# A change to a kernel

A Trainium2 kernel in raw Bass. Each change is traced through the code before it is run; then its result is given, and at the end why.

## The inputs

From the reference program:

~~~python
kernel_name = 'mk_adaln_d1_jaxref_r4_c97d4c'
~~~

The reference program's inputs, by name, type and shape:

~~~text
L0_attn_x: float32 [2, 2048, 256]
L0_attn_rms_mix_w: float32 [256]
L0_attn_rms_ffn_w: float32 [256]
L0_attn_Wg: float32 [256, 256]
L0_attn_bg: float32 [256]
L0_attn_Wv: float32 [256, 256]
L0_attn_bv: float32 [256]
L0_attn_Wd: float32 [256, 256]
L0_attn_bd: float32 [256]
L0_attn_W_gate: float32 [768, 256]
L0_attn_W_up: float32 [768, 256]
L0_attn_W_out: float32 [256, 768]
L0_ffn_router_w: float32 [256, 8]
L0_ffn_w1: float32 [8, 256, 704]
L0_ffn_v1: float32 [8, 256, 704]
L0_ffn_w2: float32 [8, 704, 256]
L0_ffn_bias: float32 [256]
L0_c: float32 [2, 256]
L0_wmod: float32 [256, 1536]
~~~

## The kernel

This version passes the check below. Parts that the changes do not touch are left out, as marked.

~~~python
from contextlib import ExitStack
import numpy as np
import concourse.bass as bass
from concourse import mybir
P = 128
B, S, D = 2, 2048, 256
T = B * S
KD = D // P
BLK = 512
TPB = BLK // P
NBLK = T // BLK
FA = 768
KFA = FA // P
E, F, TOPK = 8, 704, 2
KF = -(-F // P)
F_LAST = F - (KF - 1) * P
# ... lines 17 to 21 left out
EARLY = TOPK * EARLY_BLOCKS * BLK // E // P
EARLY_ROWS = EARLY * P
MOE_TILES = EARLY + (TOPK * T - EARLY_ROWS + E * (P - 1)) // P
SLOTS = 4
W13, W2 = KD * 2 * F, KF * D
EXPW = W13 + W2
RAW_SLOT = EXPW + 2 * KFA * (BLK + D) + 4 * KD * FA
# ... lines 29 to 34 left out
C_ID, C_TRI, C_IOTA, C_OFF, C_TOK, C_PAD = 0, P, 2 * P, 2 * P + TPB * E, 2 * P + TPB * E + E, 2 * P + TPB * E + E + B * TPB
# ... lines 36 to 57 left out
def bank_plan(step, banks):
    order = [(kind, r + o, k) for r in range(-2, NBLK) for kind, o, k in step if on(r + o)]
    order.insert(order.index(("gu", 0, 0)), order.pop(order.index(("gvd", 1, 5))))
    order += RING_TAIL
    return {u: (n % banks, order[n - banks] if n >= banks else None) for n, u in enumerate(order)}
def tp_bank(kind, q, c):
    return 0 if (kind, q) == ("h2", NBLK - 1) else c
def transpose_plan(step):
    order = [(kind, r + o, c) for r in range(-2, NBLK) for kind, o, c in step if on(r + o)]
# ... lines 67 to 87 left out
def adaln_moe_kernel(nc, x, gvd_t, gu_t, out_t, vecs, cond_t, wmod, bias, router, w13, w2, consts, out):
# ... lines 89 to 94 left out
    def at(name, shape, dt, offset=None):
        size = int(np.prod(shape[1:])) * (2 if dt == BF16 else 4)
        if offset is None:
# ... lines 98 to 100 left out
    with ctx:
        def sem(name):
            return ctx.enter_context(nc.semaphore(name))
# ... lines 104 to 107 left out
        gates = at("gates", [P, B, 2, D], F32)
# ... lines 109 to 111 left out
        scatter_mark, g_mark = at("scatter_mark", [P, 1], F32), at("g_mark", [P, 1], F32)
        place[0] = base
        gvd_raw = at("gvd_raw", [P, KD, 3 * D], F32)
        assert place[0] <= base + EXPW * 4
        place[0] = base + EXPW * 4
        hid_at = place[0]
        hid_hi, hid_lo = (at(f"hid_{s}", [P, KFA, BLK], F32R) for s in ("hi", "lo"))
        out_hi, out_lo = (at(f"out_{s}", [P, KFA, D], F32R) for s in ("hi", "lo"))
        assert base + 3 * EXPW * 4 <= place[0]
# ... lines 121 to 125 left out
        gu_hi, gu_lo = (at(f"gu_{s}", [P, KD, 2 * FA], F32R) for s in ("hi", "lo"))
# ... lines 127 to 129 left out
        hid_moe = at("hid_moe", [P, KF * P], F32)
        hidT_hi, hidT_lo = at("hidT_hi", [P, KF, P], F32R), at("hidT_lo", [P, KF - 1, P], F32R)
        y_moe = at("y_moe", [P, SLOTS, 2, D], F32)
# ... lines 133 to 135 left out
        gvd_hi, gvd_lo = (at(f"gvd_{s}", [P, KD, 3 * D], F32R) for s in ("hi", "lo"))
        xnT_hi, xnT_lo = (at(f"xnT_{s}", [P, KD, BLK], F32R) for s in ("hi", "lo"))
# ... lines 138 to 140 left out
        sg_sb = at("sg_sb", [P, KD, BLK], F32)
        tv_sb = at("tv_sb", [P, KD, BLK], F32)
        dec_sb = at("dec_sb", [P, KD, BLK], F32)
# ... lines 144 to 148 left out
        place[0] = raw_1 + EXPW * 4
        x_moe = at("x_moe", [P, SLOTS, ROW], F32)
        xT_moe_hi, xT_moe_lo = (at(f"xT_moe_{s}", [P, 2, KD, P], F32R) for s in ("hi", "lo"))
        gate_moe = at("gate_moe", [P, SLOTS, 4], F32)
        tok_moe = at("tok_moe", [P, SLOTS, 1], I32)
# ... lines 154 to 166 left out
        W_SLOT = (place[0] - base) // 4 - EXPW
        raw = at("raw", [P, RAW_SLOT + EXPW], F32, base)
        split = at("split", [P, W_SLOT + 2 * EXPW], F32R, base + EXPW * 4)
        def w_moe_hi(e, o, size):
            return split[:, bass.ds((e & 1) * W_SLOT + o, size)]
        def w_moe_lo(e, o, size):
            return split[:, bass.ds((e & 1) * W_SLOT + (EXPW + o), size)]
        assert base + (W_SLOT + 3 * EXPW) * 4 <= rest_at
        place[0] = rest_at
        xn2T_hi, xn2T_lo = (at(f"xn2T_{s}", [P, KD, BLK], F32R) for s in ("hi", "lo"))
# ... lines 177 to 181 left out
        sig_sb = at("sig_sb", [P, 2, BLK], F32)
        hf_sb = at("hf_sb", [P, 2, BLK], F32)
        rows = at("rows", [P, 2, TPB, ROW], F32)
        ct_rep = at("ct_rep", [P, KD * B, P], F32, place[0])
        hT_sb = at("hT_sb", [P, KD, BLK], F32)
# ... lines 187 to 218 left out
        top = at("top", [P, TPB, E], F32)
# ... lines 220 to 241 left out
        ident = cn[:, C_ID:C_ID + P]
        ps = ctx.enter_context(nc.psum_tensor("ps", [P, 8, BLK], F32))
# ... lines 244 to 256 left out
        w_hi, w_lo = ([sem(f"{n}_{part}") for n in ("gvd_w", "gu_w", "out_w")] for part in ("hi", "lo"))
        rows_copied = sem("rows_copied")
        raw_loaded, LOAD = sem("raw_loaded"), 16 * (2 + P // F_LAST)
# ... lines 260 to 287 left out
        we_hi, w13_lo, w2_lo, y_mm = sem("we_hi"), sem("w13_lo"), sem("w2_lo"), sem("y_mm")
# ... lines 289 to 291 left out
        def wait_bank(eng, kind, q, k):
            last = ring[kind, q, k][1]
            if last is None:
# ... lines 295 to 301 left out
        def wait_transpose(eng, kind, q, c):
            last = turns[kind, q, c]
            if last is not None:
                kind_before, p, c_before = last
                eng.wait_ge(read_out[kind_before], p * 2 + c_before + 1)
        def load_expert(eng, e, buf):
# ... lines 308 to 312 left out
            eng.dma_start(raw[:, bass.ds(o, W13)].rearrange("p (k n) -> p k n", k=KD),
                          a.rearrange("(k p) n -> p k n", p=P)).then_inc(raw_loaded, 16)
            eng.dma_start(raw[:, bass.ds(o + W13, W2 - D)].rearrange("p (k n) -> p k n", k=KF - 1),
                          b[0:(KF - 1) * P, :].rearrange("(k p) n -> p k n", p=P)).then_inc(raw_loaded, 16)
            for p in range(0, P, F_LAST):
                eng.dma_start(raw[p:p + F_LAST, bass.ds(o + EXPW - D, D)], b[(KF - 1) * P:F, :]).then_inc(raw_loaded, 16)
        PIECES = [(0, 2 * F), (2 * F, 2 * F), (W13, W2)]
        PICKED = -1
        def split_hi(act, e, n, t=None):
            if n == 0:
# ... lines 323 to 325 left out
                if t is not None:
                    act.wait_ge(raw_loaded, e * LOAD + 2 * LOAD)
                    act.wait_ge(y_mm, t.v)
            o, size = PIECES[n]
            act.activation(w_moe_hi(e, o, size), raw[:, bass.ds((e & 1) * RAW_SLOT + o, size)],
                           ACT.Copy).then_inc(we_hi, 1)
        def split_lo(eng, e, n, t=None):
            if t is not None:
# ... lines 334 to 336 left out
            i = eng.tensor_tensor(w_moe_lo(e, o, size), raw[:, bass.ds((e & 1) * RAW_SLOT + o, size)], f32(w_moe_hi(e, o, size)),
                                  ALU.subtract)
            if n >= 1:
                i.then_inc((w13_lo, w2_lo)[n - 1], 1)
        def load_weights(sp, e, buf):
            sp.wait_ge(raw_loaded, e * LOAD + LOAD)
            sp.wait_ge(w13_lo, e)
            sp.wait_ge(w2_lo, e)
# ... lines 345 to 347 left out
        def mark(g, dst):
            return g.tensor_tensor(dst, cn[:, 0:1], cn[:, 0:1], ALU.add)
# ... lines 350 to 353 left out
            return ps[:, MOD_BANK[b, n // 2], (n % 2) * D:(n % 2 + 1) * D]
        def f32(ap):
            return ap.bitcast(F32)
        rows_in = [sem(f"rows_in{n}") for n in range(SLOTS)]
        xT_t, xT_h, xT_l, a_mm, b_mm, gelu_r, hid_r = (sem(n) for n in ("xT_t", "xT_h", "xT_l", "a_mm", "b_mm", "gelu_r", "hid_r"))
# ... lines 359 to 364 stand in the diff
        a_ps, b_ps = ab_ps[:, 0:F], ab_ps[:, F:2 * F]
        AB = [(n, n * BLK, min((n + 1) * BLK, 2 * F)) for n in range(3)]
# ... lines 367 to 372 stand in the diff
            return hidT_banks[0 if early(t) else 1][:, 0:KF * P]
        def y_of(t):
            return ps[:, PS_Y_EARLY, 0:D] if early(t) and t.n < EARLY - 1 else y_ps[t.par]
        assert EARLY % 2 == 1
        class Tile:
            def __init__(self, n, turn=None):
                self.n, self.turn, self.par, self.slot = n, turn, n % 2, n % SLOTS
                self.v = n if turn is None else turn * SLOTS + n
                self.column = n - EARLY if turn is None else turn * SLOTS + (n - EARLY)
                self.round = n // SLOTS if turn is None else turn + n // SLOTS
            def near(self, d):
                return Tile(self.n + d, self.turn)
        ALONE = EARLY + 6
# ... lines 386 to 394 stand in the diff
        def to_be_split(eng, t):
            return entry(eng, TAB_SPLIT, t, E - 1)
        def picked_expert(eng):
            eng.wait_ge(picked, 1)
            return eng.value_load(pick_i[0:1, 0:1], min_val=0, max_val=E - 1)
        block = ctx.enter_context(nc.Block())
        @block.sync
        def _(sp):
            def load_x(q):
                if q >= 1:
                    sp.wait_ge(xh, q)
                sp.dma_start(x_sb[:], xf[bass.ds(q // 2 * BLK + q % 2 * S, BLK), :]
                             .rearrange("(i p) d -> p i d", p=P)).then_inc(x_in, 16)
            def load_x_again(q):
                if q >= 2:
                    sp.wait_ge(base_out, (q - 1) * 16)
                sp.dma_start(x_again[:, q % 2], xf[bass.ds(q // 2 * BLK + q % 2 * S, BLK), :]
                             .rearrange("(i p) d -> p i d", p=P)).then_inc(x_again_in[q % 2], 16)
            def store_base(q):
                sp.wait_ge(base_r, q + 1)
                sp.dma_start(out[bass.ds(q // 2 * BLK + q % 2 * S, BLK), :]
                             .rearrange("(i p) d -> p i d", p=P), x_again[:, q % 2]).then_inc(base_out, 16)
            def load_wmod(n, lo, hi):
                sp.dma_start(wmod_sb[:, :, lo:hi], wmod[:, lo:hi].rearrange("(k p) n -> p k n", p=P)).then_inc(wmod_in[n], 16)
            sp.dma_start(ct[:], cond_t).then_inc(cond_in, 16)
            load_wmod(0, 0, BLK)
# ... lines 421 to 423 left out
            load_wmod(1, BLK, 6 * D)
# ... lines 425 to 431 left out
            def step(r):
                if on(r + 2):
                    load_x(r + 2)
                if r == 3:
                    sp.wait_ge(w_lo[0], 1)
                    sp.wait_ge(w_lo[2], 1)
                    load_expert(sp, 0, 0)
                if on(r - 3) and r - 3 < NBLK - 1:
                    store_base(r - 3)
                if on(r - 1):
                    load_x_again(r - 1)
            def load_rows(t, row):
                if t.n >= SLOTS:
                    sp.wait_ge(xT_t, t.v - SLOTS + 1)
                    sp.wait_ge(gates_r, t.v - SLOTS + 1)
                sp.dma_start(x_moe[:, t.slot, :], routed[bass.ds(row, P), :]).then_inc(rows_in[t.slot], 16)
# ... lines 448 to 453 left out
            for r in range(0, NBLK + 1):
                step(r)
# ... lines 456 to 461 left out
            for n in range(SLOTS):
                load_rows(Tile(n), m * REGION + n * P)
            for n in range(SLOTS, EARLY):
# ... lines 465 to 470 left out
            for n in range(EARLY, EARLY + SLOTS):
# ... lines 472 to 474 left out
            for n in range(EARLY + SLOTS, ALONE + SLOTS - 1):
                load_by_table(Tile(n))
                if n == EARLY + SLOTS + 2:
                    load_weights(sp, 3, RAW_SLOT)
                if n >= EARLY + SLOTS + 2:
                    load_behind(Tile(n - SLOTS - 1))
            with sp.Fori(0, (MOE_TILES - ALONE) // SLOTS, 1) as turn:
                for n in range(SLOTS):
                    load_by_table(Tile(n + SLOTS + ALONE - 1, turn))
                    load_behind(Tile(n + ALONE - 2, turn))
            for n in range(SLOTS):
                sp.wait_ge(rows_in[n], ((MOE_TILES + SLOTS - 2 - n) // SLOTS + 1) * 16)
        @block.tensor
        def _(pe):
            def three(dst, a_hi, a_lo, b_hi, b_lo, first, last):
                pe.matmul(dst, a_hi, b_hi, start=first, stop=False)
                pe.matmul(dst, a_lo, b_hi, start=False, stop=False)
                return pe.matmul(dst, a_hi, b_lo, start=False, stop=last)
            def modulation(dst, b, lo, hi):
                for k in range(KD):
                    mm = pe.matmul(dst, ct_rep[:, k * B + b, :], wmod_sb[:, k, lo:hi], start=(k == 0), stop=(k == KD - 1))
                mm.then_inc(mod_mm, 1)
            def xn_transposes(q, c):
# ... lines 498 to 500 left out
                for i in range(TPB):
                    if c == 0 and (q == 0 or i == 0):
                        pe.wait_ge(xn_r, i + 1 if q == 0 else (q + 1) * TPB)
                    mm = pe.transpose(tp[c][:, i * P:(i + 1) * P], xn_sb[:, i, c * P:(c + 1) * P], ident)
                mm.then_inc(xnT_t, 1)
            def gvd(q, n):
# ... lines 507 to 519 left out
                for k in range(KD):
                    mm = three(bank("gvd", q, n), gvd_hi[:, k, w], gvd_lo[:, k, w],
                               xnT_hi[:, k, :], xnT_lo[:, k, :], k == 0, k == KD - 1)
                mm.then_inc(gvd_mm, 1)
            def state_transposes(q, u):
                pe.wait_ge(carried, (q + 1) * KD)
                wait_transpose(pe, "state", q, u)
                for i in range(2):
                    for c in range(KD):
                        t = (2 * u + i) * P
                        mm = pe.transpose(tp[u][:, i * D + c * P:i * D + (c + 1) * P], sg_sb[:, c, t:t + P], ident)
                mm.then_inc(sT_t, 1)
            def xn2_transposes(q, c):
                pe.wait_ge(xn2_r, q + 1)
                wait_transpose(pe, "xn2", q, c)
                for i in range(TPB):
                    mm = pe.transpose(tp[c][:, i * P:(i + 1) * P], xn2_sb[:, i, c * P:(c + 1) * P], ident)
                mm.then_inc(xn2T_t, 1)
            def gate_up(q, n):
# ... lines 539 to 545 left out
                for k in range(KD):
                    mm = three(bank("gu", q, n), gu_hi[:, k, w], gu_lo[:, k, w],
                               xn2T_hi[:, k, :], xn2T_lo[:, k, :], k == 0, k == KD - 1)
                mm.then_inc(gu_mm, 1)
            def ffn_out(q, u):
# ... lines 551 to 557 left out
                for i in range(2):
                    t = slice((2 * u + i) * P, (2 * u + i + 1) * P)
                    for k in range(KFA):
                        mm = three(bank("out", q, u)[:, i * D:(i + 1) * D], hid_hi[:, k, t], hid_lo[:, k, t],
                                   out_hi[:, k, :], out_lo[:, k, :], k == 0, k == KFA - 1)
                mm.then_inc(out_mm, 1)
            def h2_transposes(q, c):
                pe.wait_ge(h2_ready, q + 1)
                wait_transpose(pe, "h2", q, c)
                for i in range(TPB):
                    mm = pe.transpose(tp[tp_bank("h2", q, c)][:, i * P:(i + 1) * P], rows[:, q % 2, i, c * P:(c + 1) * P], ident)
                mm.then_inc(hT_t, 1)
            def router_logits(q):
# ... lines 571 to 577 left out
                for i in range(TPB):
                    for k in range(KD):
                        mm = pe.matmul(logits[:, i, :], hT_sb[:, k, i * P:(i + 1) * P], rw_sb[:, k, :],
                                       start=(k == 0), stop=(k == KD - 1))
                mm.then_inc(logit_mm, 1)
            def rank_tokens(q):
                pe.wait_ge(chosen_r, q + 1)
                pe.wait_ge(seen_r, q + 1)
                for i in range(TPB):
# ... lines 587 to 589 left out
                    mm = pe.matmul(ranks[:, i, :], ones[:], seen_b[:, q % 2, :], start=False, stop=True)
                mm.then_inc(rank_mm, 1)
            def x_transposes(t):
                pe.wait_ge(rows_in[t.slot], t.round * 16 + 16)
                if t.n == 0:
                    pe.wait_ge(sig_r, NBLK * KFA - 1)
                if t.n >= 1:
                    pe.wait_ge(xT_l, t.v)
                if t.n == 1:
                    pe.wait_ge(xo_r, NBLK * 2)
                if 2 <= t.n < EARLY:
                    pe.wait_ge(hidT_l, t.n - 1)
                if t.n == EARLY:
                    pe.wait_ge(mask_r, 1)
                for k in range(KD):
                    mm = pe.transpose(xT_ps(t)[:, k * P:(k + 1) * P], x_moe[:, t.slot, k * P:(k + 1) * P], ident)
                mm.then_inc(xT_t, 1)
            def first_products(t, e, banks=AB):
                for n, lo, hi in banks:
# ... lines 609 to 615 left out
                    if t.n >= 1 and n == 1:
                        pe.wait_ge(hid_r, t.v)
                    for k in range(KD):
                        w = (e, k * 2 * F + lo, hi - lo)
                        mm = three(ps[:, n, 0:hi - lo], xT_moe_hi[:, t.par, k, :], xT_moe_lo[:, t.par, k, :],
                                   w_moe_hi(*w), w_moe_lo(*w), k == 0, k == KD - 1)
                    if n >= 1:
                        mm.then_inc((a_mm, b_mm)[n - 1], 1)
            def hid_transposes(t):
                pe.wait_ge(hid_r, t.v + 1)
                if t.n == 0:
                    pe.wait_ge(xo_r, NBLK * 2)
                if t.n >= 1:
                    pe.wait_ge(hidT_l, t.v)
                if t.n < EARLY:
                    pe.wait_ge(xT_l, min(t.n + 2, EARLY))
                if t.n == EARLY:
                    pe.wait_ge(tab_ready, 1)
                    pe.wait_ge(y_r, EARLY - 1)
# ... lines 635 to 640 stand in the diff
                if t.n == 0:
                    pe.wait_ge(hT_c, NBLK * KD - 2)
                if 1 <= t.n < EARLY - 1:
                    pe.wait_ge(y_r, t.n)
                if t.n == EARLY:
                    pe.wait_ge(xT_l, EARLY)
                if t.n > EARLY:
                    pe.wait_ge(y_r, t.v - 1)
                y = y_of(t)
                for k in range(KF - 1):
                    w = (e, W13 + k * D, D)
                    three(y, hidT_hi[:, k, :], hidT_lo[:, k, :], w_moe_hi(*w), w_moe_lo(*w), k == 0, False)
                w = (e, EXPW - D, D)
                pe.matmul(y, hidT_hi[:, KF - 1, :], w_moe_hi(*w), start=False, stop=False)
                pe.matmul(y, hidT_hi[:, KF - 1, :], w_moe_lo(*w), start=False, stop=True).then_inc(y_mm, 1)
            kept = pe.alloc_register("expert_of_tile_before")
            def tile_step(t):
# ... lines 658 to 664 stand in the diff
                pe.wait_ge(slots_r, EARLY_BLOCKS)
                pe.wait_ge(seen_r, EARLY_BLOCKS + 1)
                pe.matmul(total, ones[:], seen_b[:, EARLY_BLOCKS % 2, :], start=True, stop=True).then_inc(early_mm, 1)
            def count_all():
                pe.wait_ge(slots_r, NBLK)
                pe.wait_ge(seen_r, NBLK + 1)
                pe.matmul(total, ones[:], seen_b[:, NBLK % 2, :], start=True, stop=True).then_inc(total_mm, 1)
            def table_transposes():
# ... lines 673 to 675 left out
                pe.transpose(tp[0][0:TAB_N, 0:P], tcol2[:], ident).then_inc(tab_t, 1)
            def step(r):
# ... lines 678 to 726 left out
            def fill(bank, n):
                for _ in range(n):
                    pe.matmul(ps[:, bank, :].rearrange("p (a n) -> p a n", n=P), ones[:], ones[:].unsqueeze(1).to_broadcast([P, BLK // P, P]),
                              start=True, stop=True)
# ... lines 731 to 736 left out
            for b in range(B):
                modulation(ps[:, MOD_BANK[b, 1], :], b, BLK, 2 * BLK)
            xn_transposes(0, 0)
            xn_transposes(0, 1)
            modulation(ps[:, MOD_BANK[0, 2], :], 0, 2 * BLK, 3 * BLK)
# ... lines 742 to 747 left out
            modulation(ps[:, MOD_BANK[1, 2], :], 1, 2 * BLK, 3 * BLK)
# ... lines 749 to 776 left out
            for r in range(2, 8):
                step(r)
# ... lines 779 to 782 left out
            fill(ring["gu", 7, 0][0], 6)
# ... lines 784 to 787 left out
            fill(ring["out", 6, 0][0], 4)
# ... lines 789 to 801 left out
            x_transposes(Tile(0))
# ... lines 803 to 811 left out
            x_transposes(Tile(1))
            router_logits(6)
            hid_transposes(Tile(0))
# ... lines 815 to 817 left out
            fill(0, 3)
            x_transposes(Tile(2))
            second_product(Tile(0), PICKED)
            rank_tokens(6)
            hid_transposes(Tile(1))
            first_products(Tile(2), PICKED, AB[:2])
            pe.wait_ge(hid_r, 2)
            fill(2, 4)
# ... lines 826 to 829 left out
            x_transposes(Tile(3))
            second_product(Tile(1), PICKED)
            hid_transposes(Tile(2))
# ... lines 833 to 836 left out
            second_product(Tile(2), PICKED)
            x_transposes(Tile(4))
            table_transposes()
            pe.wait_ge(gelu_r, 4)
            fill(0, 2)
            hid_transposes(Tile(3))
            first_products(Tile(4), PICKED, AB[:2])
            first_products(Tile(4), PICKED, AB[2:])
# ... lines 845 to 852 stand in the diff
            act.activation(ct_sig[:], ct[:], ACT.Silu).then_inc(cond_act, 1)
            def first_rows(b):
                if b == 0:
                    act.wait_ge(small_ready, 1)
                act.wait_ge(mod_mm, 2 * b + 1)
                act.activation(mod[:, b, M_A1, :], mod_ps(b, 1), ACT.Identity, bias=ones_f[:, 0:1]).then_inc(first_r, 1)
                act.wait_ge(mod_mm, 2 * b + 2)
                act.activation(mod[:, b, M_S1, :], mod_ps(b, 0), ACT.Copy).then_inc(first_r, 1)
            def copy_rows():
                act.wait_ge(mod_mm, 6)
                for b in range(B):
                    act.activation(g_raw[:, (2 * b) * D:(2 * b + 1) * D], mod_ps(b, 2), ACT.Copy)
                    i = act.activation(mod[:, b, M_S2, :], mod_ps(b, 3), ACT.Copy)
# ... lines 866 to 876 left out
            def split_out():
                act.wait_ge(raw_in[2], 16)
                act.activation(out_hi[:].rearrange("p k n -> p (k n)"), out_raw[:], ACT.Copy).then_inc(w_hi[2], 1)
# ... lines 880 to 889 left out
            def xn(q):
# ... lines 891 to 893 left out
                for i in range(TPB):
                    act.activation(xn_sb[:, i, :], h_sb[:, q % 2, i, :], ACT.Copy, scale=rms[:, i:i + 1]).then_inc(xn_r, 1)
            def xn_hi(q, c):
# ... lines 897 to 899 left out
                act.activation(xnT_hi[:, c, :], tp[c], ACT.Copy).then_inc(xnT_h, 1)
# ... lines 901 to 922 left out
            def xn2(q):
# ... lines 924 to 926 left out
                for i in range(TPB):
                    a = act.activation(xn2_sb[:, i, :], xa_sb[:, q % 2, i, :], ACT.Copy, scale=rms2[:, i:i + 1])
                a.then_inc(xn2_r, 1)
            def xn2_hi(q, c):
# ... lines 931 to 933 left out
                act.activation(xn2T_hi[:, c, :], tp[c], ACT.Copy).then_inc(xn2T_h, 1)
# ... lines 935 to 939 left out
            def hidden_hi(q, m):
# ... lines 941 to 943 left out
                act.activation(hid_hi[:, m, :], hf_sb[:, m % 2, :], ACT.Copy).then_inc(hid_h, 1)
            def h2_copy(q, c):
# ... lines 946 to 948 left out
                act.activation(hT_sb[:, c, :], tp[tp_bank("h2", q, c)], ACT.Copy).then_inc(hT_c, 1)
# ... lines 950 to 952 left out
            def xT_split(t):
                act.wait_ge(xT_t, t.v + 1)
                if t.n >= 2:
                    act.wait_ge(b_mm, t.v - 1)
                act.activation(xT_moe_hi[:, t.par].rearrange("p k n -> p (k n)"), xT_ps(t), ACT.Copy).then_inc(xT_h, 1)
            def gelu(t):
                act.wait_ge(a_mm, t.v + 1)
                if t.n >= 1:
                    act.wait_ge(hid_r, t.v)
                act.activation(gelu_moe[:], a_ps, ACT.Gelu).then_inc(gelu_r, 1)
            def hidT_split(t):
                act.wait_ge(hidT_t, t.v + 1)
# ... lines 965 to 970 stand in the diff
                        split_hi(act, e, n, t)
                    return
                with act.If(e > 0):
                    for n in pieces:
                        split_hi(act, e, n, t)
            def to_split_at(t):
                return 1 if t.n == EARLY else to_be_split(act, t)
            def tile_step(t):
                if t.n >= EARLY + 1:
# ... lines 980 to 988 stand in the diff
                if on(r):
                    gvd_activation(r, 0)
                if on(r - 1):
                    xn2_hi(r - 1, 0)
                if on(r - 2):
# ... lines 994 to 1087 left out
            for r in range(2, 8):
                step(r)
# ... lines 1090 to 1106 left out
            xT_split(Tile(0))
# ... lines 1108 to 1115 left out
            xT_split(Tile(1))
            hidT_split(Tile(0))
            gelu(Tile(1))
            xT_split(Tile(2))
# ... lines 1120 to 1126 left out
            xT_split(Tile(3))
# ... lines 1128 to 1131 left out
            xT_split(Tile(4))
            hidT_split(Tile(3))
            gelu(Tile(4))
            xT_split(Tile(5))
# ... lines 1136 to 1138 left out
        def _(v):
# ... lines 1140 to 1161 left out
            def halve_biases():
                v.wait_ge(vec_in, 16)
                v.tensor_scalar(half_bias[:], vec[:, V_BIAS:V_BIAS + 3 * KD], 0.5, None, ALU.mult).then_inc(halved, 1)
# ... lines 1165 to 1174 left out
            def gate_rows():
                gf = gates[:].rearrange("p b g d -> p (b g d)")
# ... lines 1177 to 1179 left out
                v.scalar_tensor_tensor(gf, g_raw[:], -1.0, g_raw[:], ALU.mult, ALU.max).then_inc(mod_rows, 1)
                v.tensor_scalar(g_raw[:], g_raw[:], 0.0, 2.0, ALU.is_ge, ALU.mult).then_inc(mod_rows, 1)
# ... lines 1182 to 1184 left out
                v.scalar_tensor_tensor(gf, g_raw[:], -1.0, gf, ALU.add, ALU.mult).then_inc(mod_rows, 1)
                v.wait_ge(mod_rows, 6)
                for b in range(B):
                    i = v.tensor_tensor(mod[:, b, M_GBB, :], gates[:, b, 1, :], bias_row[:], ALU.mult)
                i.then_inc(mod_rows, 1)
            def split_gvd():
                v.wait_ge(w_hi[0], 1)
                for k in range(KD):
                    i = v.scalar_tensor_tensor(gvd_lo[:, k, :], gvd_raw[:, k, :], vec[:, V_MIX + k:V_MIX + k + 1],
                                               f32(gvd_hi[:, k, :]), ALU.mult, ALU.subtract)
                i.then_inc(w_lo[0], 1)
            def split_gu(k):
                v.wait_ge(w_hi[1], k + 1)
                v.scalar_tensor_tensor(gu_lo[:, k, :], gu_raw[:, k, :], vec[:, V_FFN + k:V_FFN + k + 1],
                                       f32(gu_hi[:, k, :]), ALU.mult, ALU.subtract).then_inc(w_lo[1], 1)
            def split_out():
                v.wait_ge(w_hi[2], 1)
                v.tensor_tensor(out_lo[:].rearrange("p k n -> p (k n)"), out_raw[:],
                                f32(out_hi[:].rearrange("p k n -> p (k n)")), ALU.subtract).then_inc(w_lo[2], 1)
# ... lines 1204 to 1213 left out
            def front_centre(q):
# ... lines 1215 to 1219 left out
                for i in range(TPB):
                    a = v.scalar_tensor_tensor(h_sb[:, q % 2, i, :], x_sb[:, i, :], mv[:, i, 0:1],
                                               mod[:, q % 2, M_A1, :], ALU.subtract, ALU.mult)
                a.then_inc(xh, 1)
            def front_scale(q):
# ... lines 1225 to 1228 left out
                for i in range(TPB):
                    v.scalar_tensor_tensor(h_sb[:, q % 2, i, :], h_sb[:, q % 2, i, :], rstd[:, i:i + 1],
                                           mod[:, q % 2, M_S1, :], ALU.mult, ALU.add).then_inc(h_ready, 1)
            def xn_lo(q, c):
                v.wait_ge(xnT_h, q * KD + c + 1)
                v.tensor_tensor(xnT_lo[:, c, :], tp[c], f32(xnT_hi[:, c, :]), ALU.subtract).then_inc(xnT_l, 1)
            def scan(q, c):
                v.wait_ge(gvd_act, q * 3 * KD + 3 * c + 3)
                v.tensor_scalar(dec_sb[:, c, :], dec_sb[:, c, :], 0.499, 0.5, ALU.mult, ALU.add).then_inc(dec_r, 1)
# ... lines 1238 to 1241 left out
                v.tensor_tensor_scan(sg_sb[:, c, :], dec_sb[:, c, :], tv_sb[:, c, :], carry[:, q % 2, c:c + 1],
                                     ALU.mult, ALU.add).then_inc(scanned, 1)
            def keep_last(q):
                for c in range(KD):
                    v.wait_ge(scanned, q * KD + c + 1)
                    v.tensor_copy(carry[:, q % 2, c:c + 1], sg_sb[:, c, BLK - 1:BLK]).then_inc(carried, 1)
# ... lines 1248 to 1252 left out
            def xn2_lo(q, c):
                v.wait_ge(xn2T_h, q * KD + c + 1)
                v.tensor_tensor(xn2T_lo[:, c, :], tp[c], f32(xn2T_hi[:, c, :]), ALU.subtract).then_inc(xn2T_l, 1)
            def hidden(q, m):
# ... lines 1257 to 1260 left out
                v.tensor_tensor(hf_sb[:, m % 2, :], bank("gu", q, 2 * m + 1), sig_sb[:, m % 2, :], ALU.mult).then_inc(hf_r, 1)
# ... lines 1262 to 1268 left out
            def gate_xo(q):
                v.wait_ge(xo_r, (q + 1) * 2)
                v.tensor_tensor(xo_sb[:], xo_sb[:], gates[:, q % 2, 0, :].unsqueeze(1).to_broadcast([P, TPB, D]),
                                ALU.mult).then_inc(xg_r, 1)
# ... lines 1273 to 1275 left out
            def norm2_centre(q):
# ... lines 1277 to 1279 left out
                for i in range(TPB):
                    a = v.scalar_tensor_tensor(rows[:, q % 2, i, 0:D], x_again[:, q % 2, i, :], mv2[:, i, 0:1],
                                               mod[:, q % 2, M_A2, :], ALU.subtract, ALU.mult)
                a.then_inc(xh2, 1)
            def norm2_scale(q):
                v.wait_ge(rstd2_r, q + 1)
                v.wait_ge(xh2, q + 1)
                for i in range(TPB):
                    a = v.scalar_tensor_tensor(rows[:, q % 2, i, 0:D], rows[:, q % 2, i, 0:D], rstd2[:, i:i + 1],
                                               mod[:, q % 2, M_S2, :], ALU.mult, ALU.add)
                a.then_inc(h2_ready, 1)
            ROUTE = 4
            def choose(q):
                v.wait_ge(logit_mm, q + 1)
                link = chain(route, q * ROUTE)
                for i in range(TPB):
                    a = v.max(top[:, i, :], logits[:, i, :])
                link(a)
                for i in range(TPB):
                    a = v.max_index(top_i[:, i, :], top[:, i, :], logits[:, i, :])
                link(a)
                v.tensor_tensor(zz[:], logits, top[:, :, 0:1].to_broadcast([P, TPB, E]), ALU.subtract).then_inc(z_r, 1)
# ... lines 1302 to 1313 left out
            def weigh(q):
# ... lines 1315 to 1322 left out
                link(v.tensor_tensor(pp[:], ee[:], mx[:].unsqueeze(2).to_broadcast([P, TPB, E]), ALU.mult))
                v.tensor_scalar(tok_f[:, q % 2, :], tok_f[:, q % 2, :], float(BLK), None, ALU.add)
                v.tensor_tensor(rows[:, q % 2, :, D:D + E], chosen_b[:], pp[:], ALU.mult).then_inc(weighed, 1)
            SLOT = 3
            def slots(q):
# ... lines 1328 to 1330 left out
                for k in range(2):
                    i = v.tensor_tensor(pos_k[:, k], pos[:], hot[:, k], ALU.mult)
# ... lines 1333 to 1337 left out
            def take_gates(t):
                e = picked_expert(v) if early(t) else entry(v, TAB_EXPERT, t, E - 1)
                keep = ones_f[:, 0:1] if early(t) else mask[:, bass.ds(t.column, 1)]
                g, tok = gate_moe[:, t.slot, :], x_moe[:, t.slot, D + E:D + E + 1]
                v.wait_ge(rows_in[t.slot], t.round * 16 + 16)
                if t.n == EARLY:
                    v.wait_ge(mask_r, 1)
                v.tensor_scalar(g[:, 0:1], x_moe[:, t.slot, bass.ds(e + D, 1)], keep, None, ALU.mult)\
                    .then_inc(gate_steps, 1)
                v.wait_ge(gate_steps, t.v + 1)
                v.tensor_scalar(g[:, 2:3], tok, float(S), g[:, 0:1], ALU.is_ge, ALU.mult)
                v.tensor_scalar(g[:, 3:4], tok, float(S), g[:, 0:1], ALU.is_lt, ALU.mult)
                if t.n >= SLOTS:
                    v.wait_ge(added[t.slot], t.round * 16)
                v.tensor_copy(tok_moe[:, t.slot, :], tok).then_inc(gates_r, 1)
            def xT_rest(t):
                v.wait_ge(xT_h, t.v + 1)
                v.tensor_tensor(xT_moe_lo[:, t.par].rearrange("p k n -> p (k n)"), xT_ps(t),
                                f32(xT_moe_hi[:, t.par].rearrange("p k n -> p (k n)")), ALU.subtract).then_inc(xT_l, 1)
            def multiply(t):
# ... lines 1358 to 1361 left out
                v.tensor_tensor(hid_moe[:, F:KF * P], b_ps[:, F - F_LAST:F], gelu_moe[:, F - F_LAST:F], ALU.mult)
                v.tensor_tensor(hid_moe[:, 0:F], b_ps, gelu_moe[:], ALU.mult).then_inc(hid_r, 1)
            def gate_y(t):
                v.wait_ge(y_mm, t.v + 1)
                v.wait_ge(gates_r, t.v + 1)
                if t.n >= SLOTS:
                    v.wait_ge(added[t.slot], t.round * 16)
                for b in range(B):
                    i = v.scalar_tensor_tensor(y_moe[:, t.slot, b, :], y_of(t), gate_moe[:, t.slot, 3 - b:4 - b],
                                               gates[:, b, 1, :], ALU.mult, ALU.mult)
                i.then_inc(y_r, 1)
            def hidT_rest(t):
                v.wait_ge(hidT_h, t.v + 1)
                full = (KF - 1) * P
                v.tensor_tensor(hidT_lo[:].rearrange("p k n -> p (k n)"), hidT_ps(t)[:, 0:full],
                                f32(hidT_hi[:, 0:KF - 1, :].rearrange("p k n -> p (k n)")), ALU.subtract)
                v.tensor_tensor(hidT_hi[F_LAST:P, KF - 1, :], hidT_ps(t)[F_LAST:P, full:],
# ... lines 1379 to 1388 stand in the diff
                link(v.tensor_copy(counts[:], total))
                link(v.max(pick_max[:], counts[:]))
                v.max_index(pick_i[:], pick_max[:], counts[:]).then_inc(picked, 1)
            def pick_terms():
                v.wait_ge(picked, 1)
                link = chain(pick_steps, 2)
                v.tensor_scalar(tile_rows[:], cn[:, C_TILE:C_TILE + 1], float(P), None, ALU.mult)
                link(v.tensor_copy(pick_f[:], pick_i[:, 0:1]))
                link(v.tensor_scalar(picked_hot[:, 0:E], cn[:, C_IOTA:C_IOTA + E], pick_f[:, 0:1], None, ALU.is_equal))
                link(v.tensor_tensor(jump_base[:], picked_hot[:, 1:E + 1], picked_hot[:, 0:E], ALU.subtract))
                v.tensor_scalar(jump_base[:], jump_base[:], float(EARLY_ROWS), float(REGION), ALU.mult, ALU.add)
                v.tensor_scalar(pad_up[:], picked_hot[:, 0:E], -float(EARLY_ROWS), float(P - 1), ALU.mult, ALU.add)
                link(v.scalar_tensor_tensor(first_row[:], picked_hot[:, 0:1], float(EARLY_ROWS), tile_rows[:], ALU.mult, ALU.add))
            def table():
# ... lines 1403 to 1408 left out
                v.tensor_tensor(lim_step[:], lim[:, 1:E + 1], lim[:, 0:E], ALU.subtract)
                link(v.tensor_scalar(tiles_i[:], tiles_i[:], P.bit_length() - 1, None, ALU.logical_shift_right))
                link(v.tensor_copy(tiles_f[:], tiles_i[:]))
                v.tensor_tensor_scan(tiles_end[:], ones_f[:], tiles_f[:], 0.0, ALU.mult, ALU.add)
                link(v.scalar_tensor_tensor(step_e[:], tiles_f[:], -float(P), jump_base[:], ALU.mult, ALU.add))
                link(v.tensor_scalar(passed[:], tiles_end[:], cn[:, C_TILE:C_TILE + 1], None, ALU.is_le))
                v.tensor_tensor(jump[:], passed[:], step_e[:], ALU.mult)
                link(v.tensor_tensor(lim_jump[:], passed[:], lim_step[:], ALU.mult))
# ... lines 1417 to 1422 left out
                v.scalar_tensor_tensor(to_split[:], cn[:, C_IOTA:C_IOTA + E], 2.0, meets[:], ALU.add, ALU.mult)
                v.scalar_tensor_tensor(to_load[:], cn[:, C_IOTA:C_IOTA + E], 4.0, meets[:], ALU.add, ALU.mult)
                v.tensor_tensor(load_to[:], cn[:, C_BUF:C_BUF + E], meets[:], ALU.mult)
# ... lines 1426 to 1429 left out
                link(v.tensor_tensor(over[:, 0:1], tcol[:, 1:2], tcol2[:, TAB_ROW:TAB_ROW + 1], ALU.subtract))
                link(v.tensor_scalar(over_b[:], ident, over[:, 0:1], None, ALU.mult))
# ... lines 1432 to 1435 left out
            def step(r):
# ... lines 1437 to 1534 left out
            for r in range(2, 8):
                step(r)
# ... lines 1537 to 1574 left out
            gate_y(Tile(0))
# ... lines 1576 to 1585 left out
            gate_y(Tile(1))
# ... lines 1587 to 1593 left out
            gate_y(Tile(2))
            split_lo(v, 0, 1)
            multiply(Tile(4))
            xT_rest(Tile(5))
            take_gates(Tile(3))
            gate_y(Tile(3))
            take_gates(Tile(4))
# ... lines 1601 to 1607 stand in the diff
                return g.tensor_tensor(dst[:], src[:], minus_half[:], ALU.pow)
            def row(b, m):
                return mod[:, b, m, :].unsqueeze(1).to_broadcast([P, TPB, D])
            def front_rstd(q):
                g.wait_ge(aggr, (q + 1) * TPB)
                g.tensor_tensor(ve[:], mv[:, :, 1], eps_ln[:], ALU.add).then_inc(var_eps, 1)
# ... lines 1614 to 1625 left out
            def gated_value(q, c):
                g.wait_ge(sigmoid_r, q * KD + c + 1)
                g.tensor_tensor(tv_sb[:, c, :], sg_sb[:, c, :], tv_sb[:, c, :], ALU.mult).then_inc(xs_r, 1)
            def hidden_lo(q, m):
                g.wait_ge(hid_h, q * KFA + m + 1)
                g.tensor_tensor(hid_lo[:, m, :], hf_sb[:, m % 2, :], f32(hid_hi[:, m, :]), ALU.subtract).then_inc(hid_l, 1)
# ... lines 1632 to 1652 left out
            def scatter(q, i):
                if i == 0:
# ... lines 1655 to 1660 left out
                    mark(g, scatter_mark[:]).then_inc(marked, 1)
                for k in range(2):
                    g.indirect_dma_start(routed, bass.IndirectOffsetOnAxis(ap=slot_i[:, q % 2, k, i:i + 1], axis=0),
                                         rows[:, q % 2, i, :], None)\
                        .then_inc(scattered[q % 2], 16)
            def add_rows(t):
                if t.n == 0:
                    g.wait_ge(base_out, EARLY_BLOCKS * 16)
# ... lines 1669 to 1677 stand in the diff
                if t.n >= EARLY:
                    g.wait_ge(added[t.near(-1).slot], t.near(-1).round * 16 + 16)
                mark(g, g_mark[:])
                g.indirect_dma_start(out, bass.IndirectOffsetOnAxis(ap=tok_moe[:, t.slot, :], axis=0),
                                     y_moe[:, t.slot, 0, :], None,
                                     compute_op=ALU.add).then_inc(added[t.slot], 16)
            def tile_step(t):
                if t.n == EARLY:
                    for n in range(3):
                        split_lo(g, 1, n)
                else:
# ... lines 1689 to 1693 left out
            def step(r):
                if on(r + 1):
                    front_rstd(r + 1)
                if on(r - 3):
                    norm2_rstd(r - 3)
                if on(r - 2):
                    hidden_lo(r - 2, 3)
                if on(r - 2):
                    hidden_lo(r - 2, 4)
                if on(r):
                    gated_value(r, 0)
                if on(r - 2):
                    hidden_lo(r - 2, 5)
                if on(r):
                    gated_value(r, 1)
                if on(r - 4):
                    scatter(r - 4, 0)
                if on(r - 3) and r - 3 < NBLK - 1:
                    result_base(r - 3)
                if on(r - 4):
                    scatter(r - 4, 1)
                    scatter(r - 4, 2)
                    scatter(r - 4, 3)
                if on(r + 1):
                    front_rms(r + 1)
                if on(r - 1):
                    hidden_lo(r - 1, 0)
                if on(r - 2):
                    residual(r - 2)
                if on(r - 1):
                    hidden_lo(r - 1, 1)
                if on(r):
                    middle_rms(r)
                if on(r - 1):
                    hidden_lo(r - 1, 2)
# ... lines 1729 to 1744 left out
            for r in range(2, 8):
                step(r)
# ... lines 1747 to 1785 left out
            for n in range(SLOTS):
                g.wait_ge(added[n], (MOE_TILES + SLOTS - 1 - n) // SLOTS * 16)
# ... lines 1788 to 1814 left out
~~~

## The check

Each version is built for the chip and then run in the instruction-level simulator with its race detector on. The run must end, and the outputs must be finite and agree with the reference within bounds. A version can fail by a data race, a semaphore race, a deadlock, NaN or inf, wrong values, a read of memory that it has not written, or a refusal by the build. The simulator fills memory that was never written with NaN and refuses most reads of bytes that still belong to an earlier tile.

## Change 1, to the kernel above

~~~diff
--- before.py
+++ after.py
@@ -359,6 +359,7 @@
         hidT_t, hidT_h, hidT_l, y_r = (sem(n) for n in ("hidT_t", "hidT_h", "hidT_l", "y_r"))
         gate_steps, gates_r, y_sum = sem("gate_steps"), sem("gates_r"), sem("y_sum")
         added = [sem(f"added{n}") for n in range(SLOTS)]
+        last_t, last_hi, last_lo, last_gate = (sem(n) for n in ("last_t", "last_hi", "last_lo", "last_gate"))
         PS_HT, PS_Y, PS_XT, PS_Y_EARLY = (3, 5), 3, 7, RING + 1
         y_ps = [ps[:, PS_Y, 0:D], ps[:, PS_Y + 1, 0:D]]
         ab_ps = ps[:, 0:3, :].rearrange("p a n -> p (a n)")
@@ -367,6 +368,9 @@
         hidT_banks = [ps[:, n:n + 2, :].rearrange("p a n -> p (a n)") for n in PS_HT]
         def early(t):
             return t.turn is None and t.n < EARLY
+        def final(t):
+            return t.turn is None and t.n == MOE_TILES - 1
+        HALVES = [(0, KF // 2), (KF // 2, KF)]
         def xT_ps(t):
             return hidT_banks[0][:, KF * P:2 * BLK] if early(t) else ps[:, PS_XT, 0:KD * P]
         def hidT_ps(t):
@@ -386,9 +390,11 @@
         def tiles(engine, step):
             for n in range(EARLY, ALONE):
                 step(Tile(n))
-            with engine.Fori(0, (MOE_TILES - ALONE) // SLOTS, 1) as turn:
+            with engine.Fori(0, (MOE_TILES - ALONE) // SLOTS - 1, 1) as turn:
                 for n in range(ALONE, ALONE + SLOTS):
                     step(Tile(n, turn))
+            for n in range(MOE_TILES - SLOTS, MOE_TILES):
+                step(Tile(n))
         assert (MOE_TILES - ALONE) % SLOTS == 0
         def entry(eng, which, t, top):
             return eng.value_load(tab[which:which + 1, bass.ds(t.column, 1)], min_val=0, max_val=top)
@@ -635,6 +641,25 @@
                 for k in range(KF):
                     mm = pe.transpose(hidT_ps(t)[:, k * P:(k + 1) * P], hid_moe[:, k * P:(k + 1) * P], ident)
                 mm.then_inc(hidT_t, 1)
+            def last_hid_transposes(t):
+                pe.wait_ge(hid_r, t.v + 1)
+                pe.wait_ge(hidT_l, t.v)
+                for lo, hi in HALVES:
+                    for k in range(lo, hi):
+                        mm = pe.transpose(hidT_ps(t)[:, k * P:(k + 1) * P], hid_moe[:, k * P:(k + 1) * P], ident)
+                    mm.then_inc(last_t, 1)
+            def last_product(t, e):
+                pe.wait_ge(w2_lo, e + 2)
+                pe.wait_ge(y_r, t.v - 1)
+                y = y_of(t)
+                for n, (lo, hi) in enumerate(HALVES):
+                    pe.wait_ge(last_lo, n + 1)
+                    for k in range(lo, min(hi, KF - 1)):
+                        w = (e, W13 + k * D, D)
+                        three(y, hidT_hi[:, k, :], hidT_lo[:, k, :], w_moe_hi(*w), w_moe_lo(*w), k == 0, False)
+                w = (e, EXPW - D, D)
+                pe.matmul(y, hidT_hi[:, KF - 1, :], w_moe_hi(*w), start=False, stop=False)
+                pe.matmul(y, hidT_hi[:, KF - 1, :], w_moe_lo(*w), start=False, stop=True).then_inc(y_mm, 1)
             def second_product(t, e):
                 pe.wait_ge(w2_lo, e + 2)
                 pe.wait_ge(hidT_l, t.v + 1)
@@ -658,7 +683,8 @@
                 e = entry(pe, TAB_EXPERT, t, E - 1)
                 hid_transposes(t.near(-1))
                 first_products(t, e)
-                x_transposes(t.near(1))
+                if not final(t):
+                    x_transposes(t.near(1))
                 second_product(t.near(-1), PICKED if t.n == EARLY else pe.snap(kept, min_val=0, max_val=E - 1))
                 pe.reg_mov(kept, e)
             def count_early():
@@ -845,8 +871,9 @@
             second_product(Tile(3), PICKED)
             x_transposes(Tile(5))
             tiles(pe, tile_step)
-            hid_transposes(Tile(MOE_TILES - 1))
-            second_product(Tile(MOE_TILES - 1), pe.snap(kept, min_val=0, max_val=E - 1))
+            last_hid_transposes(Tile(MOE_TILES - 1))
+            fill(0, 4)
+            last_product(Tile(MOE_TILES - 1), pe.snap(kept, min_val=0, max_val=E - 1))
         @block.scalar
         def _(act):
             act.wait_ge(cond_in, 16)
@@ -965,6 +992,12 @@
                 if t.n >= 1:
                     act.wait_ge(y_mm, t.v)
                 act.activation(hidT_hi[:].rearrange("p k n -> p (k n)"), hidT_ps(t), ACT.Copy).then_inc(hidT_h, 1)
+            def last_hidT_split(t):
+                act.wait_ge(y_mm, t.v)
+                for n, (lo, hi) in enumerate(HALVES):
+                    act.wait_ge(last_t, n + 1)
+                    act.activation(hidT_hi[:, lo:hi, :].rearrange("p k n -> p (k n)"), hidT_ps(t)[:, lo * P:hi * P], ACT.Copy)\
+                        .then_inc(last_hi, 1)
             def split_behind(e, t, *pieces):
                 if isinstance(e, int):
                     for n in pieces:
@@ -980,9 +1013,13 @@
                     e_before = to_split_at(t.near(-1))
                 e = to_split_at(t)
                 gelu(t)
-                xT_split(t.near(1))
+                if not final(t):
+                    xT_split(t.near(1))
                 if t.n >= EARLY + 1:
                     split_behind(e_before, t.near(-1), 2)
+                if final(t):
+                    last_hidT_split(t)
+                    return
                 hidT_split(t)
                 split_behind(e, t, 0, 1)
             def step(r):
@@ -1379,10 +1416,38 @@
                                 f32(hidT_hi[F_LAST:P, KF - 1, :]), ALU.subtract).then_inc(hidT_l, 1)
             def tile_step(t):
                 multiply(t)
+                if final(t):
+                    last_gates(t)
+                    gate_y(t.near(-1))
+                    last_hidT_rest(t)
+                    last_y(t)
+                    return
                 xT_rest(t.near(1))
                 gate_y(t.near(-1))
                 hidT_rest(t)
                 take_gates(t.near(1))
+            def last_gates(t):
+                v.wait_ge(gates_r, t.v + 1)
+                v.wait_ge(added[t.slot], t.round * 16)
+                v.tensor_scalar(y_moe[:, t.slot, 1, :], gates[:, 0, 1, :], gate_moe[:, t.slot, 3:4], None, ALU.mult).then_inc(last_gate, 1)
+                v.wait_ge(last_gate, 1)
+                v.scalar_tensor_tensor(y_moe[:, t.slot, 1, :], gates[:, 1, 1, :], gate_moe[:, t.slot, 2:3], y_moe[:, t.slot, 1, :],
+                                       ALU.mult, ALU.add).then_inc(last_gate, 1)
+            def last_hidT_rest(t):
+                full = KF - 1
+                for n, (lo, hi) in enumerate(HALVES):
+                    v.wait_ge(last_hi, n + 1)
+                    top = min(hi, full)
+                    i = v.tensor_tensor(hidT_lo[:, lo:top, :].rearrange("p k n -> p (k n)"), hidT_ps(t)[:, lo * P:top * P],
+                                        f32(hidT_hi[:, lo:top, :].rearrange("p k n -> p (k n)")), ALU.subtract)
+                    if hi == KF:
+                        i = v.tensor_tensor(hidT_hi[F_LAST:P, full, :], hidT_ps(t)[F_LAST:P, full * P:],
+                                            f32(hidT_hi[F_LAST:P, full, :]), ALU.subtract)
+                    i.then_inc(last_lo, 1)
+            def last_y(t):
+                v.wait_ge(y_mm, t.v + 1)
+                v.wait_ge(last_gate, 2)
+                v.tensor_tensor(y_moe[:, t.slot, 0, :], y_of(t), y_moe[:, t.slot, 1, :], ALU.mult).then_inc(y_r, 1)
             def pick_expert():
                 v.wait_ge(early_mm, 1)
                 link = chain(pick_steps, 0)
@@ -1601,7 +1666,6 @@
             hidT_rest(Tile(4))
             take_gates(Tile(5))
             tiles(v, tile_step)
-            gate_y(Tile(MOE_TILES - 1))
         @block.gpsimd
         def _(g):
             def power(dst, src):
@@ -1669,9 +1733,10 @@
                 if t.n == EARLY:
                     g.wait_ge(base_out, NBLK * 16)
                 g.wait_ge(y_r, t.v + 1)
-                g.tensor_tensor(y_moe[:, t.slot, 0, :], y_moe[:, t.slot, 0, :], y_moe[:, t.slot, 1, :], ALU.add)\
-                    .then_inc(y_sum, 1)
-                g.wait_ge(y_sum, t.v + 1)
+                if not final(t):
+                    g.tensor_tensor(y_moe[:, t.slot, 0, :], y_moe[:, t.slot, 0, :], y_moe[:, t.slot, 1, :], ALU.add)\
+                        .then_inc(y_sum, 1)
+                    g.wait_ge(y_sum, t.v + 1)
                 if t.n == EARLY:
                     for d in range(1, SLOTS):
                         g.wait_ge(added[t.near(-d).slot], t.near(-d).round * 16 + 16)
~~~

### Trace

1. Hunks in order.
 - Four semaphores are added: `last_t`, `last_hi`, `last_lo`, `last_gate`.
 - `final(t)` and `HALVES` are added.
 - `tiles` runs one turn fewer, and four static tiles follow.
 - PE gains `last_hid_transposes` and `last_product`, guards `x_transposes`, and gains `fill(0, 4)` at the tail.
 - ScalarE gains `last_hidT_split`, and its `tile_step` is guarded.
 - VectorE gains `last_gates`, `last_hidT_rest` and `last_y`, and loses the trailing `gate_y`.
 - GpSimd skips the y sum for the final tile.

2. Constants. EARLY equals EARLY_BLOCKS. The calls before `tiles` end with `second_product(Tile(3))` and `x_transposes(Tile(5))`, so EARLY is 5 and EARLY_ROWS is 640. MOE_TILES = 5 + (8192 - 640 + 1016)//128 = 5 + 66 = 71. ALONE is 11, and (71 - 11)/4 = 15 turns before, 14 now. KF is 6, F_LAST is 64, and HALVES is (0,3), (3,6).

3. Do the static tiles continue the loop? The last looped tile is n=14, turn=13: v = 52+14 = 66, slot 2, par 0, round 13+3 = 16. The static ones are 67 to 70. `Tile(67).near(-1)` is Tile(66) with slot 2, par 0, round 16 and column 61, and the looped form gives 52+9 = 61. The identities match.

4. Does dropping tile 71's transposes and gates starve the loader? `load_by_table` reaches n = 17 with turn 14, v = 73. `load_rows` asks xT_t and gates_r for v - 4 + 1 = 70. Now xT_t ends at 71 (tiles 0 to 70) and gates_r ends at 71, since `take_gates(t.near(1))` at t=69 covers tile 70. The final `rows_in` waits concern loads only and still hold.

5. Skipped splits at tile 70. ScalarE no longer runs `split_behind(e, t, 0, 1)` there. The passing code never issued piece 2 behind tile 70, so a real split there would already have been incomplete. GpSimd's matching lines are left out. Nothing printed shows a new wait starved.

6. VectorE gates. `last_gates` waits `gates_r` for 71, which tile 69's step supplies, and `added[2]` for 17*16, meaning tiles 2 to 66 of slot 2 have been sent. It writes `y_moe[:, 2, 1, :]` = gates0*g3, then adds gates1*g2 after `v.wait_ge(last_gate, 1)`. `gate_y` uses column 3-b, so b=0 takes column 3 and b=1 takes column 2; these agree. The same-engine read after write has its semaphore, as the Trainium skill requires on VectorE.

7. Final result. `last_y` waits y_mm for 71 and last_gate for 2, multiplies PSUM y by the combined gate (one PSUM input, legal) and raises y_r from 70 to 71. GpSimd's `g.wait_ge(y_r, t.v + 1)` is 71. No printed line waits y_sum for 71. Algebraically y*(g0+g1) equals the old sum.

8. The tail product. `last_product` waits y_r for 69, so y bank 3 (par 0) has been read for tile 68. Half 0 multiplies k = 0..2 after last_lo 1. Half 1 multiplies k = 3, 4 after last_lo 2, then k = 5 with both weight parts. Only k==0 starts the group, and bank 3 holds nothing else at that time. The fix-up of `hidT_hi[F_LAST:P, full, :]` precedes last_lo 2, because the increment is on the later VectorE instruction. The values are right.

9. Buffer reuse. ScalarE overwrites `hidT_hi` only after `act.wait_ge(y_mm, t.v)` = 70, when tile 69's product has finished. `hidT_lo` is rewritten after `last_hi`, which follows from that. `fill(0, 4)` writes bank 0 after PE waited hid_r for 71; gelu(70) and multiply(70) are over by then, so bank 0 has no reader.

10. Deadlock? The chain is last_t, then last_hi, then last_lo, then y_mm, then y_r. VectorE's `gate_y(69)` needs y_mm 70, which PE issues before `last_hid_transposes`. PE needs hid_r 71, which `multiply(70)` gives first. It needs hidT_l 70, from tile 69's step. No cycle appears.

11. PSUM banks under `HALVES`. For the final tile `hidT_ps` is `hidT_banks[1]`, banks 5 and 6, columns 0..767. Bank 5 holds columns 0..511, so it holds k = 0, 1, 2, 3; bank 6 holds k = 4, 5. The halves cut at column 384, inside bank 5.

12. Follow PE and ScalarE there. PE issues k = 0, 1, 2 with `mm.then_inc(last_t, 1)` on k=2, then goes straight on to k=3 with no wait, writing columns 384..511 of bank 5. ScalarE passes `act.wait_ge(last_t, n + 1)` at 1 and reads `hidT_ps(t)[:, 0:384]`, bank 5, all partitions. Does anything order the k=3 write and this read? The next increment, last_t 2, comes after k=5 and gates only ScalarE's second half. PE waits for nothing until last_lo. So nothing orders them. The Trainium skill's PSUM page says a TensorE write and a ScalarE read of one bank and quadrant collide even at disjoint columns, and that the hardware does not arbitrate.

13. A second pair in the same bank. After last_hi 1, VectorE reads columns 0..383 of bank 5 in `last_hidT_rest`, while ScalarE's second instruction reads columns 384..767, which starts in bank 5. ScalarE waits only for last_t 2, not last_lo 1. Per the skill, reads by two engines collide too.

14. Did the earlier code rely on bank separation? `hid_transposes` for early tiles waits `xT_l, min(t.n + 2, EARLY)`. `xT_ps` occupies columns 768..1023 and the transposes 0..767, so the addresses are disjoint and the shared thing is bank 4. `hidT_split` waited for all six transposes, and `hidT_rest` for the whole ScalarE copy. Those orders are what the halves remove.

15. Weighing. Addresses, counts and values close everywhere printed. The open fault is bank 5: PE's k=3 transpose against ScalarE's first half, met first, then ScalarE's second half against VectorE's first. Both pairs are unordered on every schedule, and PE follows k=2 at once, so an overlap is likely. The forecast is a PSUM bank conflict; the remaining doubt is whether the detector counts disjoint columns of one bank.

Verdict before the run: it fails with a data race (chance of passing: 27 in 100).

### Result

The version failed with a data race.

~~~text
PsumBankConflict: PSUM bank conflict (core 0): Activation READ(ps) and the earlier PE WRITE(ps) both use PSUM bank 5, partitions 0-31, and nothing orders them: the earlier instruction is PE instruction #4945 and engine Activation is only synchronized with PE instructions through #4944.
Prior Instruction I-6716 :  PE Matmult out=[dt.float32@ps_set+2944:[[4096, 128], [1, 128]]] in=[dt.float32@cn_49_set:[[314, 128], [1, 128]], dt.float32@hid_moe_67_set+384:[[768, 128], [1, 128]]] start_tensor_calc=True stop_tensor_calc=True is_transpose=True tile_size=(128, 128) tile_position=(0, 0) 
Current Instruction I-8779 : ACT Activation wait:S[last_t]>=1 out=[dt.float32r@hidT_hi_68_set:[[768, 128], [1, 384]]] in=[dt.float32@ps_set+2560:[[4096, 128], [1, 384]], 0, 1, 0] func=ActivationFunctionType.Copy  update:S[last_hi]++1
~~~

## Trying a fix

Steps 11 to 13 found this. The message's PE write at byte 2944 is k=3, column 96*4=384 of bank 5; the activation at 2560 reads columns 0 to 383. `HALVES` can cut at column 512, where bank 6 starts, which separates step 13's pair too.

~~~diff
--- before.py
+++ after.py
@@ -371,5 +371,5 @@
         def final(t):
             return t.turn is None and t.n == MOE_TILES - 1
-        HALVES = [(0, KF // 2), (KF // 2, KF)]
+        HALVES = [(0, BLK // P), (BLK // P, KF)]
         def xT_ps(t):
             return hidT_banks[0][:, KF * P:2 * BLK] if early(t) else ps[:, PS_XT, 0:KD * P]
~~~

The parts become (0, 4) and (4, 6): bank 5 alone, then bank 6 alone. ScalarE reads bank 5 while PE writes bank 6, and VectorE reads bank 5 while ScalarE reads bank 6. Each count stays at two, `hidT_lo` is covered as 0 to 3 and 4, and the k=5 correction stays in part two. The y group uses bank 3. What remains is a fault hidden in left-out GpSimd lines or after the stopped instruction, so a pass is likely. Chance of passing: 89 in 100.

The patched version failed with a data race.

~~~text
RaceCondition: Single-core race (core 0)
WRITE(g_mark_55) without proper synchronization with prior op WRITE(g_mark_55) which is Pool instruction #454, but this WRITE is only synchronized with Pool instructions through #453.
Prior Instruction I-12638 :  PL TensorTensor wait:S[added0]>=288 out=[dt.float32@g_mark_55_set:[[1, 128], [1, 1]]] in=[dt.float32@cn_49_set:[[314, 128], [1, 1]], dt.float32@cn_49_set:[[314, 128], [1, 1]]] op=AluOpType.add 
Current Instruction I-12730 :  PL TensorTensor wait:S[added1]>=288 out=[dt.float32@g_mark_55_set:[[1, 128], [1, 1]]] in=[dt.float32@cn_49_set:[[314, 128], [1, 1]], dt.float32@cn_49_set:[[314, 128], [1, 1]]] op=AluOpType.add 
~~~

### A second try, on top of the first

The bank conflict is gone; a second fault that it hid now shows. Tile 69 has slot 1 and its mark waits `added0` for 17*16 + 16 = 288; tile 70's mark waits `added1` for 288. Both write `g_mark`. The prior one is Pool #454, and Pool is synchronized only through #453, which fits tile 69's y sum. In every earlier tile the next sum raised `y_sum` after the mark, and `g.wait_ge(y_sum, t.v + 1)` covered both. The added `if not final(t):` removed sum and wait together. Completion of tile 69's DMA does not stand for the mark. A repair can supply a completion of tile 69's mark and a wait for it. Letting that mark raise `y_sum` from 70 to 71 keeps the final sum away from GpSimd.

~~~diff
--- before.py
+++ after.py
@@ -1737,5 +1737,5 @@
                     g.tensor_tensor(y_moe[:, t.slot, 0, :], y_moe[:, t.slot, 0, :], y_moe[:, t.slot, 1, :], ALU.add)\
                         .then_inc(y_sum, 1)
-                    g.wait_ge(y_sum, t.v + 1)
+                g.wait_ge(y_sum, t.v + 1)
                 if t.n == EARLY:
                     for d in range(1, SLOTS):
@@ -1743,5 +1743,7 @@
                 if t.n >= EARLY:
                     g.wait_ge(added[t.near(-1).slot], t.near(-1).round * 16 + 16)
-                mark(g, g_mark[:])
+                marked_row = mark(g, g_mark[:])
+                if final(t.near(1)):
+                    marked_row.then_inc(y_sum, 1)
                 g.indirect_dma_start(out, bass.IndirectOffsetOnAxis(ap=tok_moe[:, t.slot, :], axis=0),
                                      y_moe[:, t.slot, 0, :], None,
~~~

Tile 69's sum makes `y_sum` 70, its own wait asks for 70, and its mark then makes 71. Tile 70 waits for 71, so #454 has finished before `g_mark` is written again. The extra increment comes after the wait for 70, so it cannot race with that wait. The loop's tiles are untouched, because `final` is false with a turn. A left-out reader of `y_sum` or a fault still later in the run is the remaining doubt. Chance of passing: 88 in 100.

The patched version passed the check.

The pass confirms the cut at column 512 and the mark's count together; the patched version was not run on a chip. Both faults are cured and the final sum stays off GpSimd. ScalarE's first copy now waits for four transposes, not three. In the first try, "byte 2944" and "96*4=384" are wrong: 2944 counts fp32 elements, and 2944 - 5*512 = 384, so the column that it names is right.

## Why change 1 failed

By the message and the Trainium skill's PSUM page, unordered accesses by two engines to one bank and partition quadrant conflict, even at disjoint columns. Before the change `hidT_t` rose only after k=5, and VectorE followed one whole ScalarE copy, so the shared bank was safe.

The second message shows that the check does not take GpSimd's program order between two compute instructions as completion: two writes of `g_mark` need a wait that covers the first. The sum after each mark, with its `y_sum` wait, had supplied it.

A chip would be harmed by the bank fault wherever the accesses overlap in time: by that page the hardware does not arbitrate, raises `PSUM_COLLISION`, and colliding reads mostly return wrong data. For `g_mark` no wrong result is shown: both writes store the same sum, and no printed line reads it. Not run on a chip.

The trace in hindsight. The forecast was right on the first fault; steps 11 and 12 decided it. One sentence of step 12 is false: "PE waits for nothing until last_lo", since `last_product` first waits `w2_lo` and `y_r`; both waits come after the k=3 to 5 transposes are issued, so the conclusion stands.

Step 7 followed the final sum's value and count but not the order that its wait gave to `g_mark`. Step 15's single "open fault" was therefore one too few, as the run of the first try showed.

Step 15's doubt, whether disjoint columns count, is settled by the first message. The pair in step 13 is in no message and was not run separately; the patched version lacks it, since ScalarE's second read is in bank 6 while VectorE's first is in bank 5. Step 5 leaned on left-out GpSimd lines, as it said.

To carry over. When one PSUM evacuation is cut into pieces with a semaphore each, check where every cut falls. Where it falls inside a 512-column fp32 bank and the pieces share partition quadrants, the producer's next write and the reader of the finished piece need a wait between them, and so do two engines that read the two pieces; a cut on the bank boundary needs none. When an instruction and its wait are skipped for one tile, check which other accesses that wait had ordered.
